# A change to a kernel

A Trainium2 kernel in raw Bass. Each change is traced through the code before it is run; then its result is given, and at the end why.

## The inputs

From the reference program:

~~~python
kernel_name = 'mk_cond_resid_d4_seqx_r4_86da14'
~~~

The reference program's inputs, by name, type and shape:

~~~text
x: float32 [64, 64, 512]
itok_B_1_198: int32 [64]
itok_B_0_3: int32 [64]
itok_Bx257_0_4111: int32 [64, 257]
itok_B_37_3939: int32 [64]
itok_B_0_6: int32 [64]
L0_cond_weights: float32 [200, 64, 64]
L1_cond_W_base: float32 [512, 512]
L1_cond_Wt: float32 [512, 512]
L1_cond_A: float32 [4, 16, 512]
L1_cond_B_w: float32 [4, 512, 16]
L1_cond_Wp: float32 [512, 512]
L1_cond_scaling: float32 [4]
L2_cond_Wq: float32 [512, 512]
L2_cond_Wk: float32 [256, 512]
L2_cond_Wv: float32 [256, 512]
L2_cond_Wo: float32 [512, 512]
L2_cond_q_norm_scale: float32 [64]
L2_cond_k_norm_scale: float32 [64]
L2_cond_k_blocks: float32 [4112, 4, 16, 64]
L2_cond_v_blocks: float32 [4112, 4, 16, 64]
L3_cond_W: float32 [512, 512]
L3_cond_A: float32 [8, 16, 512]
L3_cond_Bm: float32 [8, 512, 16]
L3_cond_scalings: float32 [8]
~~~

## The kernel

This version passes the check below. Parts that the changes do not touch are left out, as marked.

~~~python
from contextlib import ExitStack
import numpy as np
import concourse.bass as bass
from concourse import mybir
F32, F32R, I32 = mybir.dt.float32, mybir.dt.float32r, mybir.dt.int32
ALU, ACT, AX = mybir.AluOpType, mybir.ActivationFunctionType, mybir.AxisListType
B, T, D = 64, 64, 512
PAIRS = B // 2
KC = D // 128
H, G, HD = 8, 4, 64
NBLK, BLOCK, WINDOW = 257, 16, 256
NCACHE = 16 * NBLK
MAXPOS = NBLK * BLOCK
CONDS = 200
R = 16
E1, E3 = 4, 8
WR = T // BLOCK + 1
RD = 21
NE = WR * B
JQ = RD * 4
OQ = BLOCK // 4
ROW = OQ * G * HD
NPOS = RD * BLOCK
SKIP = float(1 << 20)
MASKED = 1e30
KEY = 1024
EPS = 1e-6
SCALE = 256.0 ** -0.5
def program(nc, t):
    with ExitStack() as whole:
        pk = nc.dram_tensor("patched_k", (NE * 4, ROW), F32).ap()
        pv = nc.dram_tensor("patched_v", (NE * 4, ROW), F32).ap()
        q_dram = nc.dram_tensor("q_rows", (PAIRS, 128, H * HD), F32).ap()
        x2_dram = nc.dram_tensor("x2_t", (PAIRS, 128, KC * 128), F32).ap()
        def keep(name, shape, dt=F32):
            return whole.enter_context(nc.sbuf_tensor(name, shape, dt))
# ... lines 37 to 48 left out
        with ExitStack() as early:
            def early_t(name, shape, dt=F32):
                return early.enter_context(nc.sbuf_tensor(name, shape, dt))
# ... lines 52 to 65 left out
def prepare(nc, ctx, t, s, w, pk, pv):
    def sb(name, shape, dt=F32):
        return ctx.enter_context(nc.sbuf_tensor(f"prep_{name}", shape, dt))
    def sem(name):
        return ctx.enter_context(nc.semaphore(f"prep_{name}"))
# ... lines 71 to 74 left out
    cols = sb("cols", [128, 4])
# ... lines 76 to 88 left out
    first = sb("first", [128, RD + WR])
# ... lines 90 to 99 left out
    ps = [ctx.enter_context(nc.psum_tensor(f"prep_ps{i}", [128, 512], F32)) for i in range(4)]
# ... lines 101 to 103 left out
    step, pe_step, dist_ready = sem("step"), sem("pe_step"), sem("dist_ready")
# ... lines 105 to 115 left out
            def link(ins, mark=None):
                n[0] += 1
                ins.then_inc(step, 1)
                dve.wait_ge(step, n[0])
                if mark:
                    marks[mark] = n[0]
# ... lines 122 to 208 left out
            link(v.tensor_scalar(s["half"][:], frow[:, 7, :], 0.25, None, ALU.add))
            link(v.tensor_scalar(s["mask1"][:], frow[:, 2, :], cols[:, 1:2], sc1[:, 0:1], ALU.is_equal, ALU.mult))
            link(v.tensor_scalar(s["mask3"][:], frow[:, 3, :], cols[:, 2:3], sc3[:, 0:1], ALU.is_equal, ALU.mult))
# ... lines 212 to 234 left out
        def _(sp):
            for dst, name in smalls:
                sp.dma_start(dst[:], t[name]).then_inc(small_in, 16)
            sp.dma_start(later[:], t["later"]).then_inc(later_in, 16)
            for dst, name in ((wt, "wt"), (at, "at"), (bt, "bt"), (wpt, "wpt")):
                sp.dma_start(dst[:], t[name]).then_inc(lora_in, 16)
            for dst, name in ((s["wo"], "wot"), (s["a3"], "a3t"), (s["b3"], "b3"), (w["normscale"], "normscale")):
                sp.dma_start(dst[:], t[name]).then_inc(keep_in, 16)
            sp.wait_ge(keep_in, 64)
            for n in range(2 * WR * 2):
                table_out = (pk, pv)[n % 2].rearrange("(j b q) f -> j q b f", j=WR, q=4)
                j, half = divmod(n // 2, 2)
                sp.wait_ge(blk_in[n % 4], 16 * (n // 4) + 16)
                for q2 in range(2):
                    sp.dma_start(table_out[j, 2 * half + q2], blkbuf[n % 4][64 * q2:64 * q2 + 64, :])\
                        .then_inc(blk_out[n % 4], 16)
            for i in range(4):
                sp.wait_ge(blk_out[i], 32 * 5)
        @block.scalar
        def _(act):
            for n, (name, h, _, _) in enumerate(split_w[0:2]):
                act.dma_start(stage[n][:], t[name]).then_inc(stage_in[n], 16)
            act.wait_ge(step, marks["keyed"])
            for j in range(RD + WR):
                nc.scalar.activation(dist[:, j, :], key[:], ACT.Abs, bias=keyed[:, j:j + 1]).then_inc(dist_ready, 1)
            for n, (name, h, _, _) in enumerate(split_w):
                if n < 2:
                    continue
                act.wait_ge(stage_free, n - 1)
                act.dma_start(stage[n % 2][:], t[name]).then_inc(stage_in[n % 2], 16)
        @block.gpsimd
        def _(pool):
            pool.wait_ge(step, marks["init_idx"])
            for n in range(2 * WR * 2):
                j, half = divmod(n // 2, 2)
                if n >= 4:
                    pool.wait_ge(blk_out[n % 4], 32 * (n // 4))
                src = t["k_rows"] if n % 2 == 0 else t["v_rows"]
                pool.indirect_dma_start(blkbuf[n % 4][:], None, src,
                                        bass.IndirectOffsetOnAxis(ap=init_idx[:, j, half:half + 1], axis=0),
                                        bounds_check=NCACHE * 4 - 1, oob_is_err=False).then_inc(blk_in[n % 4], 16)
        @block.tensor
        def _(pe):
            pe.wait_ge(lora_in, 64)
            for m in range(KC):
                for k in range(KC):
                    mm = pe.matmul(ps[0][:, m * 64:m * 64 + 64], wt[:, k, m * 128:m * 128 + 128], at[:, k, :],
                                   start=(k == 0), stop=(k == KC - 1))
            mm.then_inc(pe_step, 1)
            for d in range(2):
                for k in range(KC):
                    mm = pe.matmul(ps[1][64 * d:64 * d + 64, :], bt[:, k, :], wpt[:, k, :],
                                   start=(k == 0), stop=(k == KC - 1))
            mm.then_inc(pe_step, 1)
            pe.wait_ge(step, marks["diag"])
            for j in range(WR):
                mm = pe.matmul(ps[2][:, j * B:j * B + B], ones[:, :], diag[:, j, :], start=True, stop=True)
            mm.then_inc(pe_step, 1)
            pe.wait_ge(step, marks["over"])
            for j in range(WR):
                for j2 in range(WR):
                    mm = pe.matmul(ps[3][0:B, j * BLOCK:j * BLOCK + BLOCK], over[:, j2, j * B:j * B + B],
                                   valid[:, j2, :], start=(j2 == 0), stop=(j2 == WR - 1))
            mm.then_inc(pe_step, 1)
            pe.wait_ge(step, marks["quarter"])
            for c in range(2):
                mm = pe.transpose(ps[2][0:JQ, c * B:c * B + B], quarter[:, c, :], s["ident"][0:B, 0:B])
            mm.then_inc(pe_step, 1)
            pe.wait_ge(step, marks["move"])
            pe.transpose(ps[3][:, 128:128 + B], move[:].rearrange("b a t -> b (a t)"),
                         s["ident"][0:B, 0:B]).then_inc(pe_step, 1)
def project(nc, ctx, t, s, w, pk, pv, q_dram, x2_dram):
    GP = 4
    TURNS = PAIRS // GP
    N = GP * 128
    def sb(name, shape, dt=F32):
        return ctx.enter_context(nc.sbuf_tensor(f"proj_{name}", shape, dt))
    def sem(name):
        return ctx.enter_context(nc.semaphore(f"proj_{name}"))
# ... lines 314 to 322 left out
    NH = H + G
    sq, y, t1, t2 = (sb(n, [128, NH, HD]) for n in ("sq", "y", "t1", "t2"))
    ss, ms, rs = (sb(n, [128, NH]) for n in ("ss", "ms", "rs"))
    q_out = [sb(f"q_out{i}", [128, H, HD]) for i in range(2)]
    kv_out = [sb(f"kv_out{p}", [128, 2, G, HD]) for p in range(GP)]
    x1_ps = [ctx.enter_context(nc.psum_tensor(f"x1_ps{i}", [128, KC, 128], F32)) for i in range(2)]
    x2_ps = [ctx.enter_context(nc.psum_tensor(f"x2_ps{i}", [128, N], F32)) for i in range(3)]
    z_ps = ctx.enter_context(nc.psum_tensor("z_ps", [128, N], F32))
    q_bank = ctx.enter_context(nc.psum_tensor("q_bank", [128, N], F32))
    kv_bank = ctx.enter_context(nc.psum_tensor("kv_bank", [128, N], F32))
# ... lines 333 to 349 left out
    def turns(engine, body):
        body(0, 2)
        with engine.Fori(1, TURNS - 2) as i:
            body(i, 2)
        body(TURNS - 2, 1)
        body(TURNS - 1, 0)
    def wait(engine, semaphore, value):
        if not isinstance(value, int) or value > 0:
            engine.wait_ge(semaphore, value)
    def some(x, n=1):
        return slice(x, x + n) if isinstance(x, int) else bass.ds(x, n)
    with nc.Block() as block:
        @block.sync
        def _(sp):
            def load(n, p, before):
                wait(sp, x1_mm, before)
                sp.dma_start(xn[p][:], t["x_pairs"][some(n)].rearrange("a p n -> p (a n)")).then_inc(x_in[p], 16)
            def body(i, follow):
                if follow:
                    for p in range(GP):
                        load(GP * i + GP + p, p, GP * i + p + 1)
                sp.wait_ge(x2_raw, KC * i + KC)
                for p in range(GP):
                    sp.dma_start(x2_dram[some(GP * i + p)].rearrange("a p (k n) -> p (a k) n", k=KC),
                                 x2r[:, :, p * 128:p * 128 + 128]).then_inc(x2_stored, 16)
                for p in range(GP):
                    sp.wait_ge(turned, GP * i + p + 1)
                    sp.dma_start(q_dram[some(GP * i + p)].rearrange("a p n -> p (a n)"),
                                 q_out[p % 2][:].rearrange("p h d -> p (h d)")).then_inc(q_stored[p % 2], 16)
            for p in range(GP):
                load(p, p, 0)
            turns(sp, body)
            sp.wait_ge(x2_stored, 16 * PAIRS)
            for i in range(2):
                sp.wait_ge(q_stored[i], 16 * PAIRS // 2)
        @block.gpsimd
        def _(pool):
            def columns(c, i):
                for p in range(GP):
                    wait(pool, (cw_in, rope_in, kv_scattered)[c][p], (32 if c == 2 else 16) * i)
                pool.sem_inc(begun, 1)
                pool.tensor_copy(idx[c][:], s["pair_idx"][:, some(GP * i, GP), c]).then_inc(idx_ready[c], 1)
                pool.wait_ge(idx_ready[c], i + 1)
            def weights(n, p):
                wait(pool, mix_ready, n - GP + 1)
                pool.sem_inc(begun, 1)
                pool.indirect_dma_start(cw[p][:], None, t["l0w"],
                                        bass.IndirectOffsetOnAxis(ap=idx[0][:, p:p + 1], axis=0),
                                        bounds_check=CONDS * T - 1, oob_is_err=False).then_inc(cw_in[p], 16)
            def angles(n, p):
                wait(pool, turn_ready, n - GP + 1)
                pool.sem_inc(begun, 1)
                pool.indirect_dma_start(rope[p][:].rearrange("p a d -> p (a d)"), None, t["rope"],
                                        bass.IndirectOffsetOnAxis(ap=idx[1][:, p:p + 1], axis=0),
                                        bounds_check=MAXPOS - 1, oob_is_err=False).then_inc(rope_in[p], 16)
            def body(i, follow):
                columns(2, i)
                if follow > 0:
                    columns(1, i + 1)
                if follow > 1:
                    columns(0, i + 2)
                for p in range(GP):
                    n = GP * i + p
                    pool.wait_ge(turned, n + 1)
                    pool.wait_ge(squared, n + 1)
                    pool.sem_inc(begun, 1)
                    for kv in range(2):
                        pool.indirect_dma_start(positions[kv],
                                                bass.IndirectOffsetOnAxis(ap=idx[2][:, p:p + 1], axis=0),
                                                kv_out[p][:, kv].rearrange("p g d -> p (g d)"), None,
                                                bounds_check=NE * BLOCK - 1, oob_is_err=False)\
                            .then_inc(kv_scattered[p], 16)
                    if follow > 0:
                        angles(n + GP, p)
                    if follow > 1:
                        weights(n + 2 * GP, p)
            for p in range(GP):
                pool.memset(mix[p][:], 0.0).then_inc(mix_zero, 1)
            columns(0, 0)
            for p in range(GP):
                weights(p, p)
            columns(1, 0)
            for p in range(GP):
                angles(p, p)
            columns(0, 1)
            for p in range(GP):
                weights(GP + p, p)
            turns(pool, body)
            for p in range(GP):
                pool.wait_ge(kv_scattered[p], 32 * TURNS)
# ... lines 440 to 460 left out
            def lora(o):
                oc = slice(o * 128, o * 128 + 128)
                pe.matmul(x2_at[o][:], w["pbh"][:, oc], zs[:], start=False, stop=False)
                pe.matmul(x2_at[o][:], w["pbl"][:, oc], zs[:], start=False, stop=True).then_inc(x2_mm, 1)
            def body(i, follow):
                pe.wait_ge(x1_low, GP * i + GP)
                wait(pe, z_masked, i)
                for k in range(KC):
                    for m, (wa, xa) in enumerate((("awh", x1h), ("awh", x1l), ("awl", x1h))):
                        mm = pe.matmul(z_ps[:], w[wa][:, k, :], xa[:, k, :],
                                       start=(k == 0 and m == 0), stop=(k == KC - 1 and m == 2))
                mm.then_inc(z_mm, 1)
                base(i, 0)
                base(i, 1)
                base(i, 2)
                pe.wait_ge(z_low, i + 1)
                lora(0)
                lora(1)
                base(i, 3)
                lora(2)
                lora(3)
                if follow:
                    mix_tokens(i + 1, GP * i + GP, 0)
                for p in range(GP):
                    n = GP * i + p
                    if follow and p < GP - 1:
                        mix_tokens(i + 1, n + GP + 1, p + 1)
                    if p == 0:
                        pe.wait_ge(x2_low, KC * i + KC)
                    wait(pe, scaled, n - 1)
                    wait(pe, squared, n - 1)
                    tok = slice(p * 128, p * 128 + 128)
                    for out, wh, wl in ((q_ps[p % 2].rearrange("p a b -> p (a b)"), "wqh", "wql"),
                                        (kv_ps[p % 2].rearrange("p a b c -> p (a b c)"), "wkvh", "wkvl")):
                        for k in range(KC):
                            for m, (xa, wa) in enumerate(((x2h, wh), (x2l, wh), (x2h, wl))):
                                mm = pe.matmul(out, xa[:, k, tok], w[wa][:, k, :],
                                               start=(k == 0 and m == 0), stop=(k == KC - 1 and m == 2))
                    mm.then_inc(qkv_mm, 1)
# ... lines 500 to 503 left out
        def _(act):
            sc = nc.scalar
            def x1_part(n, p):
                act.wait_ge(x1_mm, n + 1)
                sc.copy(x1h[:, :, p * 128:p * 128 + 128], x1_ps[p % 2][:]).then_inc(x1_high, 1)
            def body(i, follow):
                act.wait_ge(z_masked, i + 1)
                sc.copy(zs[:], zm[:]).then_inc(z_high, 1)
                for o in range(KC):
                    act.wait_ge(x2_mm, KC * i + o + 1)
                    if o == 0:
                        wait(act, x2_stored, 16 * GP * i)
                    sc.copy(x2r[:, o, :], x2_at[o][:]).then_inc(x2_raw, 1)
                    sc.copy(x2h[:, o, :], x2_at[o][:]).then_inc(x2_high, 1)
                if follow:
                    x1_part(GP * i + GP, 0)
                for p in range(GP):
                    if follow and p < GP - 1:
                        x1_part(GP * i + GP + p + 1, p + 1)
                    act.wait_ge(qkv_mm, GP * i + p + 1)
                    wait(act, scaled, GP * i + p)
                    sc.activation(sq[:, 0:H, :], q_ps[p % 2], ACT.Square)
                    sc.activation(sq[:, H:NH, :], kv_ps[p % 2][:, 0], ACT.Square)
                    wait(act, kv_scattered[p], 32 * i)
                    sc.copy(kv_out[p][:, 1], kv_ps[p % 2][:, 1]).then_inc(squared, 1)
                    act.wait_ge(averaged, GP * i + p + 1)
                    sc.activation(rs[:], ms[:], ACT.Sqrt).then_inc(rooted, 1)
            for p in range(GP):
                x1_part(p, p)
            turns(act, body)
        @block.vector
        def _(dve):
            v = nc.vector
            def mixer(i, n, p):
                dve.wait_ge(cw_in[p], 16 * i + 16)
                wait(dve, x1_mm, n - GP + 1)
                for r in (slice(0, 64), slice(64, 128)):
                    ins = v.tensor_tensor(mix[p][r, r], cw[p][r, :], s["ident"][r, r], ALU.add)
                ins.then_inc(mix_ready, 1)
            def x1_rest(n, p):
                dve.wait_ge(x1_high, n + 1)
                tok = slice(p * 128, p * 128 + 128)
                v.tensor_tensor(x1l[:, :, tok], x1_ps[p % 2][:], x1h[:, :, tok].bitcast(F32), ALU.subtract)\
                    .then_inc(x1_low, 1)
            def norm_and_turn(i, n, p):
# ... lines 549 to 564 left out
                for k, (a, b) in enumerate(((0, H), (H, NH))):
# ... lines 566 to 568 left out
                    for u in range(2):
                        ins = v.tensor_tensor(t2[:, a:b, u * hh:u * hh + hh], y[:, a:b, hh - u * hh:HD - u * hh],
                                              turn[:, k, 1, u * hh:u * hh + hh].unsqueeze(1)
                                              .broadcast_to([128, m, hh]), ALU.mult)
                ins.then_inc(chain, 1)
                dve.wait_ge(chain, 3 * n + 3)
                wait(dve, q_stored[p % 2], 16 * (2 * i + p // 2))
# ... lines 576 to 578 left out
            def body(i, follow):
                dve.wait_ge(z_mm, i + 1)
                v.tensor_tensor(zm[:].rearrange("p (b t) -> p b t", t=T), z_ps[:].rearrange("p (b t) -> p b t", t=T),
                                s["mask1"][:, some(2 * GP * i, 2 * GP)].unsqueeze(2).broadcast_to([128, 2 * GP, T]),
                                ALU.mult).then_inc(z_masked, 1)
                dve.wait_ge(z_high, i + 1)
                v.tensor_tensor(zs[64:128, :], zm[64:128, :], zs[64:128, :].bitcast(F32), ALU.subtract)\
                    .then_inc(z_low, 1)
                if follow:
                    for p in range(GP):
                        mixer(i + 1, GP * i + GP + p, p)
                for o in range(KC):
                    dve.wait_ge(x2_high, KC * i + o + 1)
                    v.tensor_tensor(x2l[:, o, :], x2r[:, o, :], x2h[:, o, :].bitcast(F32), ALU.subtract)\
                        .then_inc(x2_low, 1)
                if follow:
                    x1_rest(GP * i + GP, 0)
                for p in range(GP):
                    if follow and p < GP - 1:
                        x1_rest(GP * i + GP + p + 1, p + 1)
                    norm_and_turn(i, GP * i + p, p)
# ... lines 600 to 605 left out
def attend(nc, ctx, t, s, pk, pv, q_dram, x2_dram):
    QUAD = 4
    def sb(name, shape, dt=F32):
        return ctx.enter_context(nc.sbuf_tensor(f"attn_{name}", shape, dt))
    def sem(name):
        return ctx.enter_context(nc.semaphore(f"attn_{name}"))
# ... lines 612 to 625 left out
    x3, x3h, x3l = sb("x3", [128, KC, 128]), sb("x3h", [128, KC, 128], F32R), sb("x3l", [128, KC, 128], F32R)
    z3 = sb("z3", [128, 128])
    outs = [sb(f"outs{i}", [128, D]) for i in range(2)]
    def pb(name):
        return ctx.enter_context(nc.psum_tensor(name, [128, 512], F32))
    kt_ps, s_ps, pt_ps = ([pb(f"{n}{i}") for i in range(2)] for n in ("kt_ps", "s_ps", "pt_ps"))
    o_ps, m_ps = pb("o_ps"), pb("m_ps")
    begun = sem("begun")
    idx_ready = sem("idx_ready")
    k_base, k_in = [sem(f"k_base{i}") for i in range(2)], [sem(f"k_in{i}") for i in range(2)]
    v_base, v_in = [sem(f"v_base{i}") for i in range(QUAD)], [sem(f"v_in{i}") for i in range(QUAD)]
    q_in, x2_in = [sem(f"q_in{i}") for i in range(2)], [sem(f"x2_in{i}") for i in range(2)]
    keys_high, keys_split, keys_mm, keys_out = (sem(n) for n in ("keys_high", "keys_split", "keys_mm", "keys_out"))
    q_high, q_split, q_mm, q_out = (sem(n) for n in ("q_high", "q_split", "q_mm", "q_out"))
# ... lines 640 to 643 left out
    values_mm, o_out = sem("values_mm"), sem("o_out")
    wo_mm, x3_sum, x3_high, x3_low = sem("wo_mm"), sem("x3_sum"), sem("x3_high"), sem("x3_low")
    z3_mm, z3_out, l3_mm, out_ready = sem("z3_mm"), sem("z3_out"), sem("l3_mm"), sem("out_ready")
    out_stored = [sem(f"out_stored{i}") for i in range(2)]
    QUADS = B // QUAD
    def quads(engine, body):
        body(0, True, False)
        with engine.Fori(1, QUADS - 1) as i:
            body(i, False, False)
        body(QUADS - 1, False, True)
    def wait(engine, semaphore, value):
        if not isinstance(value, int) or value > 0:
            engine.wait_ge(semaphore, value)
    def one(x):
        return slice(x, x + 1) if isinstance(x, int) else bass.ds(x, 1)
    with nc.Block() as block:
        @block.sync
        def _(sp):
            def load_q(pair, u, uses):
                wait(sp, q_split, uses)
                sp.dma_start(qn[u][:], q_dram[one(pair)].rearrange("a p n -> p (a n)")).then_inc(q_in[u], 16)
            def store(pair, u):
                sp.wait_ge(out_ready, pair + 1)
                sp.dma_start(t["out_pairs"][one(pair)].rearrange("a p n -> p (a n)"), outs[u][:])\
                    .then_inc(out_stored[u], 16)
            def body(i, first, last):
                for u in range(2):
                    pair = 2 * i + u
                    if not (last and u == 1):
                        load_q(pair + 1, (u + 1) % 2, pair)
                    wait(sp, x3_sum, pair - 1)
                    sp.dma_start(x2[u][:].rearrange("p k n -> p (k n)"),
                                 x2_dram[one(pair)].rearrange("a p n -> p (a n)")).then_inc(x2_in[u], 16)
                    if not first:
                        store(pair - 2, u)
            load_q(0, 0, 0)
            quads(sp, body)
            for u in range(2):
                store(PAIRS - 2 + u, u)
            for u in range(2):
                sp.wait_ge(out_stored[u], 16 * PAIRS // 2)
        @block.gpsimd
        def _(pool):
            def gather(dst, table, col, bound, done):
                pool.sem_inc(begun, 1)
                pool.indirect_dma_start(dst[:].rearrange("p o g d -> p (o g d)"), None, table, bass.IndirectOffsetOnAxis(ap=col, axis=0),
                                        bounds_check=bound, oob_is_err=False).then_inc(done, 16)
            def columns(row, r, turns):
                wait(pool, v_in[r], 16 * turns)
                pool.sem_inc(begun, 1)
                pool.tensor_copy(ridx[r][:], s["row_idx"][:, one(row), :].rearrange("p a k -> p (a k)"))\
                    .then_inc(idx_ready, 1)
                pool.wait_ge(idx_ready, row + 1)
            def keys(row, r):
                wait(pool, keys_split, G * (row - 1))
                gather(kt[r % 2], t["k_rows"], ridx[r][:, 0:1], NCACHE * 4 - 1, k_base[r % 2])
            def keys_written(row, r, uses):
                pool.wait_ge(k_base[r % 2], 16 * uses)
                gather(kt[r % 2], pk, ridx[r][:, 1:2], NE * 4 - 1, k_in[r % 2])
            def values(row, r):
                wait(pool, values_mm, 2 * (row - 3))
                gather(vt[r], t["v_rows"], ridx[r][:, 0:1], NCACHE * 4 - 1, v_base[r])
            def values_written(r, turns):
                pool.wait_ge(v_base[r], 16 * turns)
                gather(vt[r], pv, ridx[r][:, 1:2], NE * 4 - 1, v_in[r])
            def body(i, first, last):
                for r in range(QUAD):
                    b = QUAD * i + r
                    n, m = (r + 1) % QUAD, (r + 2) % QUAD
                    if not (last and r >= QUAD - 2):
                        columns(b + 2, m, i + (r + 2) // QUAD)
                        keys(b + 2, m)
                    if not (last and r == QUAD - 1):
                        values(b + 1, n)
                    if not (last and r >= QUAD - 2):
                        keys_written(b + 2, m, 2 * i + (r + 2) // 2 + 1)
                    if not (last and r == QUAD - 1):
                        values_written(n, i + 1 + (r + 1) // QUAD)
            for r in range(2):
                columns(r, r, 0)
                keys(r, r)
                keys_written(r, r, 1)
            values(0, 0)
            values_written(0, 1)
            quads(pool, body)
        @block.tensor
        def _(pe):
            def turn_probs(b, r, g):
                pe.wait_ge(normed, G * (b - 1) + g + 1)
                wait(pe, probs_out[g % 2], 2 * (b - 1) + g // 2)
                for o in range(4):
                    mm = pe.transpose(pt_ps[g % 2][0:JQ, o * 128:o * 128 + 128],
                                      prob[(r - 1) % 2][:, g, o * JQ:o * JQ + JQ], s["ident"][:])
                mm.then_inc(probs_mm, 1)
            def scores(b, r, g, pair):
                pe.wait_ge(keys_out, G * b + g + 1)
                if g == 0 and r % 2 == 0:
                    pe.wait_ge(q_out, 4 * pair + 4)
                wait(pe, masked, G * b + g - 1)
                for m in range(2):
                    mm = pe.matmul(s_ps[g % 2][:, 0:NPOS],
                                   qs[r // 2][:, m, r % 2, 2 * g:2 * g + 2, :].rearrange("p h t -> p (h t)"),
                                   ks[r % 2][:, g, :], start=(m == 0), stop=(m == 1))
                mm.then_inc(scores_mm, 1)
            def turn_keys(n, g):
                pe.wait_ge(keys_split, G * n + g + 1)
                wait(pe, keys_out, G * n + g - 1)
                for o in range(OQ):
                    mm = pe.transpose(kt_ps[g % 2][:, o * JQ:o * JQ + JQ],
                                      kd[:, g, o].rearrange("p a d -> p (a d)").bitcast(F32), s["ident"][0:JQ, 0:JQ])
                mm.then_inc(keys_mm, 1)
            def turn_q(pair, u, step):
                if step == 0:
                    pe.wait_ge(q_split, pair + 1)
                elif step == 3:
                    wait(pe, out_ready, pair - 1)
                wait(pe, q_out, 4 * pair + step)
                for hh in range(4):
                    window = qd[:, 4 * (step // 2) + hh].rearrange("p a d -> p (a d)")
                    at = HD * (step % 2)
                    mm = pe.transpose(m_ps[:, hh * 128:hh * 128 + 128], window[:, at:at + 128].bitcast(F32),
                                      s["ident"][:])
                mm.then_inc(q_mm, 1)
            def values(b, r, i, c, pair):
                for j in range(2):
                    pe.wait_ge(probs_out[j], 2 * (b - 1) + c + 1)
                if c == 0:
                    pe.wait_ge(v_in[(r - 1) % QUAD], 16 * (i + (r > 0)))
                    if r % 2 == 1:
                        wait(pe, o_out, pair)
                at = ((r - 1) % 2) * 256 + c * 128
                for o in range(4):
                    for g2 in range(2):
                        mm = pe.matmul(o_ps[64 * g2:64 * g2 + 64, at:at + 128],
                                       vt[(r - 1) % QUAD][:, o, 2 * c + g2, :],
                                       pt[2 * c + g2][:, o, :], start=(o == 0), stop=(o == 3))
                mm.then_inc(values_mm, 1)
            def wo(pair):
                pe.wait_ge(o_out, pair)
                wait(pe, out_ready, pair - 1)
                pe.wait_ge(q_out, min(4 * pair + 7, 4 * PAIRS) if isinstance(pair, int) else 4 * pair + 7)
                for m in range(KC):
                    for k in range(KC):
                        mm = pe.matmul(m_ps[:, m * 128:m * 128 + 128], s["wo"][:, k, m * 128:m * 128 + 128],
                                       ot[:, :, k, :], start=(k == 0), stop=(k == KC - 1))
                mm.then_inc(wo_mm, 1)
            def lora3(pair):
                pe.wait_ge(x3_sum, pair)
                for k in range(KC):
                    mm = pe.matmul(m_ps[:, 0:128], s["a3"][:, k, :], x3[:, k, :], start=(k == 0), stop=(k == KC - 1))
                mm.then_inc(z3_mm, 1)
            def out3(pair):
                pe.wait_ge(z3_out, pair)
                pe.wait_ge(x3_low, pair)
                for k in range(KC):
                    for m, (xa, wa) in enumerate(((x3h, "w3h"), (x3l, "w3h"), (x3h, "w3l"))):
                        pe.matmul(m_ps[:], xa[:, k, :], s[wa][:, k, :], start=(k == 0 and m == 0), stop=False)
                pe.matmul(m_ps[:], z3[:], s["b3"][:], start=False, stop=True).then_inc(l3_mm, 1)
            def body(i, first, last):
                for r in range(QUAD):
                    b, pair, u = QUAD * i + r, 2 * i + r // 2, r // 2
                    before, after = not (first and r == 0), not (last and r == QUAD - 1)
                    for g in range(G):
                        if before:
                            turn_probs(b, r, g)
                        scores(b, r, g, pair)
                        if after:
                            turn_keys(b + 1, g)
                        if not (last and u == 1) and (r % 2 == 0 and g > 0 or r % 2 == 1 and g == 3):
                            turn_q(pair + 1, (u + 1) % 2, g - 1 if r % 2 == 0 else 3)
                        if r % 2 == 1 and not (first and u == 0) and g < 3:
                            (wo, lora3, out3)[g](pair)
                        if before and g >= 2:
                            values(b, r, i, g - 2, pair)
            for g in range(G):
                turn_keys(0, g)
            for step in range(4):
                turn_q(0, 0, step)
            quads(pe, body)
            for g in range(G):
                turn_probs(B, 0, g)
                if g >= 2:
                    values(B, 0, QUADS, g - 2, PAIRS)
            wo(PAIRS)
            lora3(PAIRS)
            out3(PAIRS)
        @block.scalar
        def _(act):
            sc = nc.scalar
            def probs_copy(b, g):
                act.wait_ge(probs_mm, G * (b - 1) + g + 1)
                wait(act, values_mm, 2 * (b - 1))
                sc.copy(pt[g][:].rearrange("p o c -> p (o c)"), pt_ps[1][0:JQ, :]).then_inc(probs_out[1], 1)
            def mask_distance(row, r):
                wait(act, masked, G * (row - 1))
                sc.activation(mask[r % 2][:], s["pcol"][:], ACT.Abs, bias=s["centre"][:, one(row)])\
                    .then_inc(distances, 1)
            def exponents(b, r, g):
                act.wait_ge(masked, G * b + g + 1)
                p = prob[r % 2][:, g, :]
                sc.activation(p, p, ACT.Exp, bias=low[:, r % 2, g:g + 1], scale=-1.0,
                              accum_out=rsum[:, r % 2, g:g + 1]).then_inc(exped, 1)
            def keys_part(n, rn, g, uses):
                if g == 0:
                    act.wait_ge(k_in[rn % 2], 16 * uses)
                wait(act, keys_mm, G * (n - 1) + g + 1)
                sc.copy(kd[:, g, :, 0], kt[rn % 2][:, :, g]).then_inc(keys_high, 1)
            def keys_copy(n, rn, g):
                act.wait_ge(keys_mm, G * n + g + 1)
                sc.copy(ks[rn % 2][:, g, :], kt_ps[g % 2][:, 0:NPOS]).then_inc(keys_out, 1)
            def q_part(pair, u, uses):
                act.wait_ge(q_in[u], 16 * uses)
                wait(act, q_mm, 4 * pair)
                sc.copy(qd[:, :, 0:3:2, :].rearrange("p h a d -> p a h d"),
                        qn[u][:].rearrange("p (h d) -> p h d", h=H).unsqueeze(1).broadcast_to([128, 2, H, HD]))\
                    .then_inc(q_high, 1)
            def o_copy(pair):
                act.wait_ge(values_mm, 4 * pair)
                wait(act, wo_mm, pair - 1)
                sc.copy(ot[:].rearrange("p b k t -> p (b k t)"), o_ps[:]).then_inc(o_out, 1)
            def x3_copy(pair):
                act.wait_ge(x3_sum, pair)
                wait(act, l3_mm, pair - 1)
                sc.copy(x3h[:], x3[:]).then_inc(x3_high, 1)
            def out_copy(pair, u, uses):
                act.wait_ge(l3_mm, pair)
                wait(act, out_stored[u], 16 * uses)
                sc.copy(outs[u][:], m_ps[:]).then_inc(out_ready, 1)
            def body(i, first, last):
                for r in range(QUAD):
                    b, pair, u = QUAD * i + r, 2 * i + r // 2, r // 2
                    before, after = not (first and r == 0), not (last and r == QUAD - 1)
                    tail = r % 2 == 1 and not (first and u == 0)
                    for g in range(G):
                        if tail and g == 0:
                            o_copy(pair)
                        if before and g % 2 == 1:
                            probs_copy(b, g)
                        exponents(b, r, g)
                        if after:
                            keys_copy(b + 1, r + 1, g)
                        if g < 3 and after:
                            keys_part(b + 1, r + 1, g + 1, 0)
                        elif g == 3 and not (last and r >= QUAD - 2):
                            keys_part(b + 2, r + 2, 0, 2 * i + (r + 2) // 2 + 1)
                        if r % 2 == 0 and g == 0 and not (last and u == 1):
                            q_part(pair + 1, (u + 1) % 2, i + 1 + u)
                        if tail and g == 0:
                            x3_copy(pair)
                        if after and g == 1:
                            mask_distance(b + 1, r + 1)
                        if tail and g == 2:
                            out_copy(pair, (u + 1) % 2, i + u - 1)
            mask_distance(0, 0)
            for g in range(G):
                keys_part(0, 0, g, 1)
            q_part(0, 0, 1)
            for g in range(G):
                keys_copy(0, 0, g)
            keys_part(1, 1, 0, 1)
            quads(act, body)
            for g in (1, 3):
                probs_copy(B, g)
            o_copy(PAIRS)
            x3_copy(PAIRS)
            out_copy(PAIRS, 1, QUADS - 1)
        @block.vector
        def _(dve):
            v = nc.vector
            def mask_far(row, r):
                dve.wait_ge(distances, row + 1)
                v.tensor_scalar(mask[r % 2][:], mask[r % 2][:], s["half"][:, one(row)], MASKED,
                                ALU.is_gt, ALU.mult).then_inc(mask_step, 1)
            def probs_copy(b, g):
                dve.wait_ge(probs_mm, G * (b - 1) + g + 1)
                wait(dve, values_mm, 2 * (b - 1))
                v.tensor_copy(pt[g][:].rearrange("p o c -> p (o c)"), pt_ps[0][0:JQ, :]).then_inc(probs_out[0], 1)
            def inverse(n, r, g):
                dve.wait_ge(exped, n)
                v.reciprocal(rinv[:, r % 2, g:g + 1], rsum[:, r % 2, g:g + 1]).then_inc(summed, 1)
            def lowest(r, g):
                v.tensor_tensor_reduce(prob[r % 2][:, g, :], s_ps[g % 2][:, 0:NPOS], mask[r % 2][:], 1.0, 3e38,
                                       ALU.add, ALU.min, low[:, r % 2, g:g + 1]).then_inc(masked, 1)
            def normalise(n, r, g):
                dve.wait_ge(summed, n)
                p = prob[r % 2][:, g, :]
                v.tensor_scalar(p, p, rinv[:, r % 2, g:g + 1], None, ALU.mult).then_inc(normed, 1)
            def keys_rest(n, rn, g):
                dve.wait_ge(keys_high, G * n + g + 1)
                v.tensor_tensor(kd[:, g, :, 1], kt[rn % 2][:, :, g], kd[:, g, :, 0].bitcast(F32), ALU.subtract)\
                    .then_inc(keys_split, 1)
            def q_rest(pair, u):
                dve.wait_ge(q_high, pair + 1)
                v.tensor_tensor(qd[:, :, 1, :], qn[u][:].rearrange("p (h d) -> p h d", h=H),
                                qd[:, :, 0, :].bitcast(F32), ALU.subtract).then_inc(q_split, 1)
            def q_copy(pair, u, step):
                dve.wait_ge(q_mm, 4 * pair + step + 1)
                h = 4 * (step // 2)
                v.tensor_copy(qs[u][:, step % 2, :, h:h + 4, :],
                              m_ps[:].rearrange("p (h b t) -> p b h t", h=4, b=2)).then_inc(q_out, 1)
            def x3_add(pair, u, uses):
                dve.wait_ge(wo_mm, pair)
                dve.wait_ge(x2_in[u], 16 * uses)
                v.tensor_tensor(x3[:], m_ps[:].rearrange("p (k n) -> p k n", k=KC), x2[u][:], ALU.add)\
                    .then_inc(x3_sum, 1)
            def x3_rest(pair):
                dve.wait_ge(x3_high, pair)
                v.tensor_tensor(x3l[:], x3[:], x3h[:].bitcast(F32), ALU.subtract).then_inc(x3_low, 1)
            def z3_mask(pair):
                dve.wait_ge(z3_mm, pair)
                cols = slice(2 * pair - 2, 2 * pair) if isinstance(pair, int) else bass.ds(2 * pair - 2, 2)
                v.tensor_tensor(z3[:].rearrange("p (b t) -> p b t", b=2),
                                m_ps[:, 0:128].rearrange("p (b t) -> p b t", b=2),
                                s["mask3"][:, cols].unsqueeze(2).broadcast_to([128, 2, T]), ALU.mult)\
                    .then_inc(z3_out, 1)
            def body(i, first, last):
                for r in range(QUAD):
                    b, pair, u = QUAD * i + r, 2 * i + r // 2, r // 2
                    before, after = not (first and r == 0), not (last and r == QUAD - 1)
                    tail = r % 2 == 1 and not (first and u == 0)
                    for g in range(G):
                        if before and g % 2 == 0:
                            probs_copy(b, g)
                        prev = (G * b + g, r, g - 1) if g > 0 else (G * b, r - 1, G - 1)
                        dve.wait_ge(scores_mm, G * b + g + 1)
                        if g == 0:
                            dve.wait_ge(mask_step, b + 1)
                        if g > 0 or before:
                            inverse(*prev)
                        lowest(r, g)
                        if g > 0 or before:
                            normalise(*prev)
                        if g < 3 and after:
                            keys_rest(b + 1, r + 1, g + 1)
                        elif g == 3 and not (last and r >= QUAD - 2):
                            keys_rest(b + 2, r + 2, 0)
                        if not (last and u == 1):
                            if r % 2 == 0 and g == 0:
                                q_rest(pair + 1, (u + 1) % 2)
                            elif r % 2 == 0 or g == 3:
                                q_copy(pair + 1, (u + 1) % 2, g - 1 if r % 2 == 0 else 3)
                        if tail and g == 0:
                            x3_add(pair, (u + 1) % 2, i + u)
                        if tail and g == 1:
                            x3_rest(pair)
                            z3_mask(pair)
                        if after and g == 3:
                            mask_far(b + 1, r + 1)
            mask_far(0, 0)
            for g in range(G):
                keys_rest(0, 0, g)
            q_rest(0, 0)
            keys_rest(1, 1, 0)
            for step in range(4):
                q_copy(0, 0, step)
            quads(dve, body)
            inverse(G * B, QUAD - 1, G - 1)
            normalise(G * B, QUAD - 1, G - 1)
            for g in (0, 2):
                probs_copy(B, g)
            x3_add(PAIRS, 1, QUADS)
            x3_rest(PAIRS)
            z3_mask(PAIRS)
def kernel(**inputs):
    import concourse.bacc as bacc
    from concourse.bass_utils import run_bass_kernel_spmd
    a = {k: np.asarray(v) for k, v in inputs.items()}
    def chunks(m):
        return m.reshape(KC, 128, m.shape[1]).transpose(1, 0, 2)
    def quarters(m):
        return m.transpose(0, 2, 1, 3).reshape(NCACHE * 4, ROW)
    def rows(m):
        return np.broadcast_to(m, (128,) + m.shape)
# ... lines 1017 to 1026 left out
    laid = {
# ... lines 1028 to 1044 left out
        "sc1": np.tile(np.repeat(a["L1_cond_scaling"], R), 2)[:, None],
# ... lines 1046 to 1055 left out
    for name, m in laid.items():
        arrays[f"in_{name}"] = np.ascontiguousarray(m)
        t[name] = nc.dram_tensor(f"in_{name}", m.shape, mybir.dt.from_np(m.dtype), kind="ExternalInput").ap()
    t["out_pairs"] = nc.dram_tensor("out", (PAIRS, 128, D), F32, kind="ExternalOutput").ap()
# ... lines 1060 to 1063 left out
~~~

## The check

Each version is built for the chip and then run in the instruction-level simulator with its race detector on. The run must end, and the outputs must be finite and agree with the reference within bounds. A version can fail by a data race, a semaphore race, a deadlock, NaN or inf, wrong values, a read of memory that it has not written, or a refusal by the build. The simulator fills memory that was never written with NaN and refuses most reads of bytes that still belong to an earlier tile.

## Change 1, to the kernel above

~~~diff
--- before.py
+++ after.py
@@ -630,6 +630,7 @@
         return ctx.enter_context(nc.psum_tensor(name, [128, 512], F32))
     kt_ps, s_ps, pt_ps = ([pb(f"{n}{i}") for i in range(2)] for n in ("kt_ps", "s_ps", "pt_ps"))
     o_ps, m_ps = pb("o_ps"), pb("m_ps")
+    z_ps = kt_ps[1][:, 384:512]
     begun = sem("begun")
     idx_ready = sem("idx_ready")
     k_base, k_in = [sem(f"k_base{i}") for i in range(2)], [sem(f"k_in{i}") for i in range(2)]
@@ -681,7 +682,7 @@
             for u in range(2):
                 store(PAIRS - 2 + u, u)
             for u in range(2):
-                sp.wait_ge(out_stored[u], 16 * PAIRS // 2)
+                sp.wait_ge(out_stored[u], 16 * PAIRS // 2 + 16)
         @block.gpsimd
         def _(pool):
             def gather(dst, table, col, bound, done):
@@ -755,8 +756,9 @@
             def turn_q(pair, u, step):
                 if step == 0:
                     pe.wait_ge(q_split, pair + 1)
-                elif step == 3:
-                    wait(pe, out_ready, pair - 1)
+                    wait(pe, out_ready, pair - 2)
+                elif step == 2:
+                    wait(pe, x3_sum, pair - 1)
                 wait(pe, q_out, 4 * pair + step)
                 for hh in range(4):
                     window = qd[:, 4 * (step // 2) + hh].rearrange("p a d -> p (a d)")
@@ -778,41 +780,53 @@
                                        vt[(r - 1) % QUAD][:, o, 2 * c + g2, :],
                                        pt[2 * c + g2][:, o, :], start=(o == 0), stop=(o == 3))
                 mm.then_inc(values_mm, 1)
-            def wo(pair):
-                pe.wait_ge(o_out, pair)
-                wait(pe, out_ready, pair - 1)
-                pe.wait_ge(q_out, min(4 * pair + 7, 4 * PAIRS) if isinstance(pair, int) else 4 * pair + 7)
-                for m in range(KC):
+            def wo(pair, half):
+                if half == 0:
+                    pe.wait_ge(o_out, pair)
+                    wait(pe, out_ready, pair - 1)
+                    pe.wait_ge(q_out, min(4 * pair + 6, 4 * PAIRS) if isinstance(pair, int) else 4 * pair + 6)
+                for m in (2 * half, 2 * half + 1):
                     for k in range(KC):
                         mm = pe.matmul(m_ps[:, m * 128:m * 128 + 128], s["wo"][:, k, m * 128:m * 128 + 128],
                                        ot[:, :, k, :], start=(k == 0), stop=(k == KC - 1))
-                mm.then_inc(wo_mm, 1)
+                if half == 1:
+                    mm.then_inc(wo_mm, 1)
             def lora3(pair):
                 pe.wait_ge(x3_sum, pair)
+                wait(pe, z3_out, pair - 1)
                 for k in range(KC):
-                    mm = pe.matmul(m_ps[:, 0:128], s["a3"][:, k, :], x3[:, k, :], start=(k == 0), stop=(k == KC - 1))
+                    mm = pe.matmul(z_ps, s["a3"][:, k, :], x3[:, k, :], start=(k == 0), stop=(k == KC - 1))
                 mm.then_inc(z3_mm, 1)
-            def out3(pair):
-                pe.wait_ge(z3_out, pair)
-                pe.wait_ge(x3_low, pair)
-                for k in range(KC):
+            def out3(pair, half):
+                if half == 0:
+                    pe.wait_ge(x3_low, pair)
+                    pe.wait_ge(x3_sum, pair)
+                    pe.wait_ge(q_out, min(4 * pair + 8, 4 * PAIRS) if isinstance(pair, int) else 4 * pair + 8)
+                for k in (2 * half, 2 * half + 1):
                     for m, (xa, wa) in enumerate(((x3h, "w3h"), (x3l, "w3h"), (x3h, "w3l"))):
                         pe.matmul(m_ps[:], xa[:, k, :], s[wa][:, k, :], start=(k == 0 and m == 0), stop=False)
-                pe.matmul(m_ps[:], z3[:], s["b3"][:], start=False, stop=True).then_inc(l3_mm, 1)
+                if half == 1:
+                    pe.wait_ge(z3_out, pair)
+                    pe.matmul(m_ps[:], z3[:], s["b3"][:], start=False, stop=True).then_inc(l3_mm, 1)
             def body(i, first, last):
                 for r in range(QUAD):
                     b, pair, u = QUAD * i + r, 2 * i + r // 2, r // 2
                     before, after = not (first and r == 0), not (last and r == QUAD - 1)
+                    tail = r % 2 == 1 and not (first and u == 0)
                     for g in range(G):
+                        scores(b, r, g, pair)
                         if before:
                             turn_probs(b, r, g)
-                        scores(b, r, g, pair)
                         if after:
                             turn_keys(b + 1, g)
-                        if not (last and u == 1) and (r % 2 == 0 and g > 0 or r % 2 == 1 and g == 3):
-                            turn_q(pair + 1, (u + 1) % 2, g - 1 if r % 2 == 0 else 3)
-                        if r % 2 == 1 and not (first and u == 0) and g < 3:
-                            (wo, lora3, out3)[g](pair)
+                        if r % 2 == 0 and not first and g < 2:
+                            out3(pair - 1, g)
+                        if tail and g < 2:
+                            wo(pair, g)
+                        if g >= 2 and not (last and u == 1):
+                            turn_q(pair + 1, (u + 1) % 2, 2 * (r % 2) + g - 2)
+                        if tail and g == 3:
+                            lora3(pair)
                         if before and g >= 2:
                             values(b, r, i, g - 2, pair)
             for g in range(G):
@@ -822,11 +836,15 @@
             quads(pe, body)
             for g in range(G):
                 turn_probs(B, 0, g)
-                if g >= 2:
+                if g < 2:
+                    out3(PAIRS - 1, g)
+                else:
                     values(B, 0, QUADS, g - 2, PAIRS)
-            wo(PAIRS)
+            for half in range(2):
+                wo(PAIRS, half)
             lora3(PAIRS)
-            out3(PAIRS)
+            for half in range(2):
+                out3(PAIRS, half)
         @block.scalar
         def _(act):
             sc = nc.scalar
@@ -867,7 +885,7 @@
                 sc.copy(x3h[:], x3[:]).then_inc(x3_high, 1)
             def out_copy(pair, u, uses):
                 act.wait_ge(l3_mm, pair)
-                wait(act, out_stored[u], 16 * uses)
+                act.wait_ge(out_stored[u], 16 * uses + 16)
                 sc.copy(outs[u][:], m_ps[:]).then_inc(out_ready, 1)
             def body(i, first, last):
                 for r in range(QUAD):
@@ -877,33 +895,37 @@
                     for g in range(G):
                         if tail and g == 0:
                             o_copy(pair)
+                        if r % 2 == 0 and not first and g == 2:
+                            out_copy(pair - 1, u, i - 1)
+                        exponents(b, r, g)
                         if before and g % 2 == 1:
                             probs_copy(b, g)
-                        exponents(b, r, g)
                         if after:
                             keys_copy(b + 1, r + 1, g)
-                        if g < 3 and after:
-                            keys_part(b + 1, r + 1, g + 1, 0)
-                        elif g == 3 and not (last and r >= QUAD - 2):
-                            keys_part(b + 2, r + 2, 0, 2 * i + (r + 2) // 2 + 1)
+                        if g == 0 and after:
+                            keys_part(b + 1, r + 1, 3, 0)
+                        elif g > 0 and not (last and r >= QUAD - 2):
+                            keys_part(b + 2, r + 2, g - 1, 2 * i + (r + 2) // 2 + 1)
                         if r % 2 == 0 and g == 0 and not (last and u == 1):
                             q_part(pair + 1, (u + 1) % 2, i + 1 + u)
-                        if tail and g == 0:
-                            x3_copy(pair)
                         if after and g == 1:
                             mask_distance(b + 1, r + 1)
                         if tail and g == 2:
-                            out_copy(pair, (u + 1) % 2, i + u - 1)
+                            x3_copy(pair)
+            for i in range(2):
+                act.sem_inc(out_stored[i], 16)
             mask_distance(0, 0)
             for g in range(G):
                 keys_part(0, 0, g, 1)
             q_part(0, 0, 1)
             for g in range(G):
                 keys_copy(0, 0, g)
-            keys_part(1, 1, 0, 1)
+            for g in range(3):
+                keys_part(1, 1, g, 1)
             quads(act, body)
-            for g in (1, 3):
-                probs_copy(B, g)
+            probs_copy(B, 1)
+            out_copy(PAIRS - 1, 0, QUADS - 1)
+            probs_copy(B, 3)
             o_copy(PAIRS)
             x3_copy(PAIRS)
             out_copy(PAIRS, 1, QUADS - 1)
@@ -953,7 +975,7 @@
                 dve.wait_ge(z3_mm, pair)
                 cols = slice(2 * pair - 2, 2 * pair) if isinstance(pair, int) else bass.ds(2 * pair - 2, 2)
                 v.tensor_tensor(z3[:].rearrange("p (b t) -> p b t", b=2),
-                                m_ps[:, 0:128].rearrange("p (b t) -> p b t", b=2),
+                                z_ps.rearrange("p (b t) -> p b t", b=2),
                                 s["mask3"][:, cols].unsqueeze(2).broadcast_to([128, 2, T]), ALU.mult)\
                     .then_inc(z3_out, 1)
             def body(i, first, last):
@@ -973,18 +995,18 @@
                         lowest(r, g)
                         if g > 0 or before:
                             normalise(*prev)
-                        if g < 3 and after:
-                            keys_rest(b + 1, r + 1, g + 1)
-                        elif g == 3 and not (last and r >= QUAD - 2):
-                            keys_rest(b + 2, r + 2, 0)
+                        if g < 2 and after:
+                            keys_rest(b + 1, r + 1, g + 2)
+                        elif g >= 2 and not (last and r >= QUAD - 2):
+                            keys_rest(b + 2, r + 2, g - 2)
                         if not (last and u == 1):
-                            if r % 2 == 0 and g == 0:
+                            if r % 2 == 0 and g == 1:
                                 q_rest(pair + 1, (u + 1) % 2)
-                            elif r % 2 == 0 or g == 3:
-                                q_copy(pair + 1, (u + 1) % 2, g - 1 if r % 2 == 0 else 3)
-                        if tail and g == 0:
+                            elif g >= 2:
+                                q_copy(pair + 1, (u + 1) % 2, 2 * (r % 2) + g - 2)
+                        if tail and g == 1:
                             x3_add(pair, (u + 1) % 2, i + u)
-                        if tail and g == 1:
+                        if tail and g == 3:
                             x3_rest(pair)
                             z3_mask(pair)
                         if after and g == 3:
@@ -993,7 +1015,8 @@
             for g in range(G):
                 keys_rest(0, 0, g)
             q_rest(0, 0)
-            keys_rest(1, 1, 0)
+            for g in range(2):
+                keys_rest(1, 1, g)
             for step in range(4):
                 q_copy(0, 0, step)
             quads(dve, body)
~~~

### Trace

1. The hunks.
- `z_ps = kt_ps[1][:, 384:512]`: a new view into the bank of `kt_ps[1]`.
- SP: the final `out_stored` wait is raised by 16.
- `turn_q`: step 0 waits `out_ready >= pair-2`, step 2 waits `x3_sum >= pair-1`.
- `wo` and `out3` are split in halves; `lora3` writes `z_ps`; the PE body is reordered.
- PE epilogue: `out3(PAIRS-1)` added.
- ACT `out_copy` waits 16 more; two `sem_inc(out_stored, 16)`; `keys_part` runs three groups ahead; `x3_copy` and `out_copy` move.
- DVE: `z3_mask` reads `z_ps`; `keys_rest` runs two groups ahead; `q_rest`, `q_copy`, `x3_add`, `x3_rest` move.

2. Do the columns of `z_ps` overlap the keys? JQ=84, OQ=4, NPOS=336. `turn_keys` writes columns 0:336 and `keys_copy` reads 0:336. `z_ps` is 384:512: disjoint bytes, same bank, and both span all 128 partitions. The start flag of `lora3` clears written-bits only, and its four matmuls are consecutive on PE, so the sum is whole.

3. Are the engines kept apart on that bank? The Trainium skill, "PSUM — Partial Sum Buffer", states that two engines on one bank and quadrant at once collide even at disjoint columns, reader against reader included. First tail row: i=0, r=3, b=3, pair=1.
- PE at g=3: `turn_keys(4, 3)` writes `kt_ps[1]` and raises `keys_mm` to 20; then `lora3(1)` writes `z_ps`.
- ACT at g=3: `keys_copy(4, 4, 3)` waits `keys_mm >= 4*4+3+1 = 20`, reads `kt_ps[1][:, 0:NPOS]`, raises `keys_out` to 20.
- `lora3(1)` waits `x3_sum >= 1` and (skipped, value 0) `z3_out`. `x3_add(1)` sits at DVE g=1, before this copy.
- Earlier PE waits: `turn_keys(4,3)` needs `keys_out >= 18`, `scores(3,3)` needs 16. Between the two writes, `turn_q(2, 0, 3)` waits `q_out >= 11`, raised at DVE g=2. DVE g=2 depends on ACT through `exped >= 14` and `keys_high >= 21`, both from ACT g=1. None reaches ACT g=3.
So the PE write of `z_ps` and the ACT read of `kt_ps[1]` are unordered, and both are released by the same point in the PE stream.

4. The reader of `z_ps`. `z3_mask(1)` waits `z3_mm >= 1`, after `x3_rest(1)` waits `x3_high >= 1` (ACT g=2). Earlier at DVE g=3: `exped >= 15` (ACT g=2) and `keys_rest(5, 5, 1)` with `keys_high >= 22` (ACT g=2). Nothing orders it against `keys_copy(4,4,3)`: a DVE read and an ACT read on one bank. The next PE write there, `turn_keys(5, 1)`, follows `scores(4,1)` with `masked >= 16` and `turn_probs(4,0,1)` with `normed >= 14`, both raised before `z3_mask(1)`. In `turn_keys(5,0)`, `keys_split >= 21` comes from DVE g=2; `turn_keys(5,1)` needs 22, raised at g=3 just ahead of `z3_mask`. `out3(0, 0)` waits only zeros and `q_out >= 8`. For later pairs `x3_low >= pair-1` is old too. That is a second unordered pair, repeating on each odd row.

5. `out3(0)` is a new call. At i=0, r=2, `first` is true, so none runs. At i=1, r=0, pair=2: `out3(1)`. Correction to step 4: the call after b=3 is `out3(1, 0)`, which waits `x3_low >= 1`. `x3_rest(1)` precedes `z3_mask(1)` on DVE, so `turn_keys(5,1)` remains unordered with `z3_mask(1)`; the `z3_out >= 1` wait comes in `out3(1,1)`, after that transpose. At i=1, r=2: `out3(2)`. The epilogue gives 31 and 32. Total 32 increments of `l3_mm`.

6. Output buffers. `out_copy(1, 0, 0)` at i=1, r=0 waits `out_stored[0] >= 16` (the seed) and writes `outs[0]`; SP `store(0, 0)` waits `out_ready >= 1` and reads it. `out_copy(2, 1, 0)` writes `outs[1]`. `out_copy(3, 0, 1)` waits 32: seed plus one store. The epilogue waits 256 = 16 + 15 stores. The final count is 16 + 256 = 272, matching SP. The seed precedes every store through ACT order and `out_ready`. Whether a sequencer increment on a semaphore that a DMA later uses is accepted, the Trainium skill does not settle: it advises a zero semaphore at first DMA use. This stays a possible fault.

7. `m_ps` turns. Order per pair p: even row `out3(p-1)` at g=0,1, `turn_q(p+1)` steps 0,1; odd row `wo(p)` at g=0,1, steps 2,3.
- Step 0 of `turn_q(p+1)` waits `out_ready >= p-1`: the `out_copy(p-1)` at ACT g=2. Closed.
- `wo(p,0)` waits `q_out >= 4p+6`: step 1 of p+1 copied (4(p+1)+2).
- Step 2 waits `x3_sum >= p`, after the `x3_add(p)` read.
- `out3(p,0)` waits `q_out >= 4p+8`; for p=31 the minimum is 128, the total of 32 pairs times 4.

8. Key pipeline. `keys_part(b+2, g-1)` overwrites `kd[:, g-1, :, 0]` after `keys_mm >= 4(b+1)+g`, the transpose of row b+1, group g-1. `keys_rest` follows by `keys_high`. Order of increments on ACT: row b g=0 gives (b+1,3), then (b+2,0..2); on DVE (b+1,2),(b+1,3),(b+2,0),(b+2,1). Both are monotone, and the prologues give (1,0..2) and (1,0..1). ACT g=1 of row b waits `k_in` for row b+2; Pool's `keys(b+2)` waits `keys_split >= 4(b+1)`, raised at row b-1, g=1. Before it Pool waits `values_mm >= 2(b-3)`, long met.

9. A cycle? Even row: PE g=2 `turn_q` step 0 needs `out_copy` at the head of ACT g=2, which needs `l3_mm` from PE g=1, and `q_split` from DVE g=1, which needs `q_high` from ACT g=0. Odd row: ACT g=0 `o_copy(p)` needs `values_mm >= 4p`; `values(b)` covers row b-1, so the count is 2b after row b=2p, giving 4p. `x3_add` at DVE g=1 needs `wo_mm` from PE g=1; `turn_probs(b, g=1)` needs a `normed` from the previous row. `x3_copy` at ACT g=2 follows. SP: `store(p-2)` waits `out_ready >= p-1` (even row 2p), after the load of `x2` for p and of q for p+1 in issue order. No cycle appears.

10. `x3` and `z3`. `x3_add(p)` overwrites `x3` after `wo_mm >= p`, which follows `lora3(p-1)` on PE, and `out3(p-1,0)` waited `x3_low`, covering `x3_copy` and `x3_rest`. `x3_copy(p)` waits `l3_mm >= p-1`. `z3_mask(p)` follows `x3_rest(p)`, hence `l3_mm >= p-1`, so `z3` is free.

11. Weighing. Counts, buffers and queue orders close. The bank of `kt_ps[1]` does not: from b=3 on, the `lora3` write and the `z3_mask` read have no order against the ACT `keys_copy` read, and the DVE read has none against the next `turn_keys` write. The missing order holds on every schedule. The seeded `out_stored` semaphore is only a possible fault and ranks below. The remaining doubt is whether the detector tracks PSUM by bank or by byte, since the bytes are disjoint. The forecast is a PSUM bank conflict reported as a data race.

Verdict before the run: it fails with a data race (chance of passing: 22 in 100).

### Result

The version failed with a data race.

~~~text
PsumBankConflict: PSUM bank conflict (core 0): Activation READ(kt_ps1) and the earlier PE WRITE(kt_ps1) both use PSUM bank 1, partitions 0-31, and nothing orders them: the earlier instruction is PE instruction #1765 and engine Activation is only synchronized with PE instructions through #1757.
Prior Instruction I-3794 :  PE Matmult out=[dt.float32@kt_ps1_set+384:[[512, 128], [1, 128]]] in=[dt.float32@attn_x3_set+384:[[512, 128], [1, 128]], dt.float32@a3_set+384:[[512, 128], [1, 128]]] start_tensor_calc=False stop_tensor_calc=True tile_size=(128, 128) tile_position=(0, 0)  update:S[attn_z3_mm]++1
Current Instruction I-5128 : ACT TensorCopy wait:S[attn_keys_mm]>=20 out=[dt.float32r@attn_ks0_set+1008:[[1344, 128], [1, 336]]] in=[dt.float32@kt_ps1_set:[[512, 128], [1, 336]]]  update:S[attn_keys_out]++1
~~~

## Trying a fix

Step 3 found it: PE I-3794 is `lora3` writing `z_ps`, ACT I-5128 is `keys_copy` released at `keys_mm` 20, and ACT knows PE only through #1757, before #1765. Step 4's `z3_mask` read is the same slip. `m_ps` needs only PE waits: on `q_out` before, `z3_out` after.

~~~diff
--- before.py
+++ after.py
@@ -631,5 +631,5 @@
     kt_ps, s_ps, pt_ps = ([pb(f"{n}{i}") for i in range(2)] for n in ("kt_ps", "s_ps", "pt_ps"))
     o_ps, m_ps = pb("o_ps"), pb("m_ps")
-    z_ps = kt_ps[1][:, 384:512]
+    z_ps = m_ps[:, 0:128]
     begun = sem("begun")
     idx_ready = sem("idx_ready")
@@ -795,4 +795,5 @@
                 pe.wait_ge(x3_sum, pair)
                 wait(pe, z3_out, pair - 1)
+                pe.wait_ge(q_out, min(4 * pair + 8, 4 * PAIRS) if isinstance(pair, int) else 4 * pair + 8)
                 for k in range(KC):
                     mm = pe.matmul(z_ps, s["a3"][:, k, :], x3[:, k, :], start=(k == 0), stop=(k == KC - 1))
@@ -800,4 +801,5 @@
             def out3(pair, half):
                 if half == 0:
+                    pe.wait_ge(z3_out, pair)
                     pe.wait_ge(x3_low, pair)
                     pe.wait_ge(x3_sum, pair)
@@ -807,5 +809,4 @@
                         pe.matmul(m_ps[:], xa[:, k, :], s[wa][:, k, :], start=(k == 0 and m == 0), stop=False)
                 if half == 1:
-                    pe.wait_ge(z3_out, pair)
                     pe.matmul(m_ps[:], z3[:], s["b3"][:], start=False, stop=True).then_inc(l3_mm, 1)
             def body(i, first, last):
~~~

`lora3` now follows the last `q_copy` and `x3_add` reads of `m_ps`, and `out3` half 0 follows `z3_mask`, so every turn on the bank is ordered. No cycle appears: `q_copy` step 3 needs only earlier PE work, and `z3_mask` directly follows the `x3_rest` already awaited. The last count is capped at 128. Left over are the seeded `out_stored` semaphore and anything that the first conflict hid. Chance of passing: 84 in 100.

The patched version passed the check.

The run confirms that, with `z_ps` in `m_ps`, the check finds no conflict; the patched version was not run on a chip. The patch cures the fault. It gives up the bank outside `m_ps` and the overlap of `z3_mask` with `out3` half 0. "`q_copy` step 3 needs only earlier PE work" is false: DVE also waits for ACT through `exped` and `keys_high`, both raised by ACT `g = 2`. The patch's added `q_out` wait and its moved `z3_out` wait were not tested apart.

## Why change 1 failed

The Trainium skill, "PSUM — Partial Sum Buffer", decides the case: two engines on one bank and quadrant must be ordered even where their columns are disjoint. Before the change `kt_ps[1]` held only the key transposes, guarded by `keys_mm` and `keys_out`; `lora3` wrote `m_ps`, and `out3` began behind `z3_out`. By that page, a chip on which the two accesses overlap raises a collision error, and the read can return wrong keys (not run).

The trace in hindsight. Step 3 decided it. One slip in step 4: "`out3(0, 0)` waits only zeros" names a call that never occurs; it is `out3(1, 0)`, waiting `x3_low >= 1`, `x3_sum >= 1` and `q_out >= 12`, as step 5 partly corrected. Step 5's opening, "`out3(0)` is a new call", repeats the slip: `not first` skips that call, as the step itself goes on to say. Step 4's "repeating on each odd row" is too wide: row 1 has no `lora3`, and row 63 has no `keys_copy` or later key transpose, so the pairs occur on odd rows 3 to 61. The message settles step 11's doubt: tracking is by bank. The patched version keeps the seed and the waits on `out_stored` and passes, so the check accepts them. The rule that step 6 cites, that a DMA's semaphore must be zero at its first DMA use, is still not kept, and this was not run on a chip. The `z3_mask` races of step 4 were not reported (not run separately).

To carry over. When a change places a new PSUM view in the spare columns of a bank already in use, list every reader and writer of that bank on each engine and find a wait, or a chain of waits, that orders each cross-engine pair that shares a quadrant; disjoint columns in the same quadrant do not keep them apart.
